# Attention output projection moved from the P bank to the O bank, with the attention loop on the tensor, scalar and vector engines reordered

A Trainium2 kernel in raw Bass, reviewed for correctness before it was run.

## The reference

~~~python
import numpy as np
import jax
import jax.numpy as jnp
def _softmax(x, axis=-1):
    return jax.nn.softmax(x, axis=axis)
def _gelu(x):
    return jax.nn.gelu(x, approximate=True)
def _silu(x):
    return jax.nn.silu(x)
def _sigmoid(x):
    return jax.nn.sigmoid(x)
def _layernorm(x, axis=-1, eps=1e-05):
    m = jnp.mean(x, axis=axis, keepdims=True)
    v = jnp.var(x, axis=axis, keepdims=True)
    return (x - m) / jnp.sqrt(v + eps)
def _scatter_add(tgt, idx, src, axis=0):
    return tgt.at[idx].add(src)
def _segment_sum(src, seg, n):
    return jax.ops.segment_sum(src, seg, n)
kernel_name = 'mk_cond_seq_d2_seqx_r8_354294'
def setup_inputs(seed: int=0):
    np.random.seed(seed)
    _w = jnp.asarray
    def _rec_inputs():
        import jax
        import jax.numpy as jnp
        _rk = jax.random.key(seed)
        x = -0.0002928 + 1 * jax.random.normal(jax.random.fold_in(_rk, 1), (16, 128, 128), jnp.float32)
        _lenS = 128 - jax.random.randint(jax.random.fold_in(_rk, 7), (16,), 0, max(1, 128 // 4) + 1, jnp.int32)
        _lenS2 = 128 - jax.random.randint(jax.random.fold_in(_rk, 8), (16,), 0, max(1, 128 // 4) + 1, jnp.int32)
        cond_1024 = 0.000887014 + 1.03683 * jax.random.normal(jax.random.fold_in(_rk, 11), (16, 128), jnp.float32)
        fside_BxSx3_0 = jax.random.uniform(jax.random.fold_in(_rk, 12), (16, 128, 3), jnp.float32, 0.0, 0.999943)
        return (x, cond_1024, fside_BxSx3_0)
    x, cond_1024, fside_BxSx3_0 = _rec_inputs()
    def _L0_cond_setup():
        import jax, jax.numpy as jnp
        import numpy as np
        HID = 128
        HEADS = 16
        HEAD_DIM = HID // HEADS
        ROPE_DIM = HEAD_DIM // 6 * 6
        HALF = ROPE_DIM // 3 // 2
        SWIGLU_HID = int(2 * (HID * 4) / 3)
        EPS = 1e-06
        THETA = 10000.0
        def rmsnorm(x, w, eps=EPS):
            xf = x.astype(jnp.float32)
            v = jnp.mean(xf * xf, axis=-1, keepdims=True)
            return w * (xf * jax.lax.rsqrt(v + eps)).astype(x.dtype)
        def modulate(x, shift, scale):
            return x * (1.0 + scale) + shift
        def rope_freqs():
            return 1.0 / THETA ** (jnp.arange(HALF, dtype=jnp.float32) / HALF)
        def apply_rope3d(q, k, positions):
            freqs = rope_freqs()
            ang = positions[..., :, None] * freqs
            ang = ang.reshape(ang.shape[0], ang.shape[1], -1)
            cos = jnp.cos(ang)[:, :, None, :]
            sin = jnp.sin(ang)[:, :, None, :]
            def rot(t):
                B, N, H, D = t.shape
                tr = t.reshape(B, N, H, D // 2, 2)
                t0, t1 = (tr[..., 0], tr[..., 1])
                out = jnp.stack([t0 * cos - t1 * sin, t0 * sin + t1 * cos], axis=-1)
                return out.reshape(B, N, H, D)
            return (rot(q), rot(k))
        key = jax.random.key(seed)
        ks = jax.random.split(key, 12)
        B, N = (2, 256)
        s = 0.02
        return {'x': jax.random.normal(ks[0], (B, N, HID), jnp.float32), 'c': jax.random.normal(ks[1], (B, HID), jnp.float32), 'positions': jax.random.uniform(ks[2], (B, N, 3), jnp.float32), 'norm1_w': jnp.ones((HID,), jnp.float32), 'qkv_w': jax.random.normal(ks[3], (3 * HID, HID), jnp.float32) * s, 'q_norm_w': jnp.ones((HEAD_DIM,), jnp.float32), 'k_norm_w': jnp.ones((HEAD_DIM,), jnp.float32), 'proj_w': jax.random.normal(ks[4], (HID, HID), jnp.float32) * s, 'proj_b': jnp.zeros((HID,), jnp.float32), 'norm2_w': jnp.ones((HID,), jnp.float32), 'w1': jax.random.normal(ks[5], (SWIGLU_HID, HID), jnp.float32) * s, 'w3': jax.random.normal(ks[6], (SWIGLU_HID, HID), jnp.float32) * s, 'w2': jax.random.normal(ks[7], (HID, SWIGLU_HID), jnp.float32) * s, 'ada_w': jax.random.normal(ks[8], (6 * HID, HID), jnp.float32) * s, 'ada_b': jnp.zeros((6 * HID,), jnp.float32)}
    _L0_cond_all = _L0_cond_setup()
    _L0_cond_in = {k: v for k, v in _L0_cond_all.items() if k in ('norm1_w', 'qkv_w', 'q_norm_w', 'k_norm_w', 'proj_w', 'proj_b', 'norm2_w', 'w1', 'w3', 'w2', 'ada_w', 'ada_b')}
    del _L0_cond_all
    def _L1_cond_setup():
        import jax, jax.numpy as jnp
        import numpy as np
        H = 16
        EPS = 1e-05
        def layer_norm(x, g, b):
            mu = jnp.mean(x, axis=-1, keepdims=True)
            var = jnp.var(x, axis=-1, keepdims=True)
            return (x - mu) * jax.lax.rsqrt(var + EPS) * g + b
        key = jax.random.key(seed)
        ks = jax.random.split(key, 8)
        B, T, D, TE = (4, 512, 128, 128)
        s = 0.02
        return {'x': jax.random.normal(ks[0], (B, T, D), jnp.float32), 'emb': jax.random.normal(ks[1], (B, 1, TE), jnp.float32), 'gate_msa': jax.random.normal(ks[2], (B, 1, D), jnp.float32), 'norm_g': jnp.ones((D,), jnp.float32), 'norm_b': jnp.zeros((D,), jnp.float32), 'Wq': jax.random.normal(ks[3], (D, D), jnp.float32) * s, 'bq': jnp.zeros((D,), jnp.float32), 'Wk': jax.random.normal(ks[4], (D, D), jnp.float32) * s, 'bk': jnp.zeros((D,), jnp.float32), 'Wv': jax.random.normal(ks[5], (D, D), jnp.float32) * s, 'bv': jnp.zeros((D,), jnp.float32), 'emb_W': jax.random.normal(ks[6], (TE, 2 * D), jnp.float32) * s, 'emb_b': jnp.zeros((2 * D,), jnp.float32), 'sn_g': jnp.ones((D,), jnp.float32), 'sn_b': jnp.zeros((D,), jnp.float32), 'out_W': jax.random.normal(ks[7], (D, D), jnp.float32) * s, 'out_b': jnp.zeros((D,), jnp.float32)}
    _L1_cond_all = _L1_cond_setup()
    _L1_cond_in = {k: v for k, v in _L1_cond_all.items() if k in ('norm_g', 'norm_b', 'Wq', 'bq', 'Wk', 'bk', 'Wv', 'bv', 'emb_W', 'emb_b', 'sn_g', 'sn_b', 'out_W', 'out_b')}
    del _L1_cond_all
    return {'x': x, 'cond_1024': cond_1024, 'fside_BxSx3_0': fside_BxSx3_0, 'L0_cond_norm1_w': _L0_cond_in['norm1_w'], 'L0_cond_qkv_w': _L0_cond_in['qkv_w'], 'L0_cond_q_norm_w': _L0_cond_in['q_norm_w'], 'L0_cond_k_norm_w': _L0_cond_in['k_norm_w'], 'L0_cond_proj_w': _L0_cond_in['proj_w'], 'L0_cond_proj_b': _L0_cond_in['proj_b'], 'L0_cond_norm2_w': _L0_cond_in['norm2_w'], 'L0_cond_w1': _L0_cond_in['w1'], 'L0_cond_w3': _L0_cond_in['w3'], 'L0_cond_w2': _L0_cond_in['w2'], 'L0_cond_ada_w': _L0_cond_in['ada_w'], 'L0_cond_ada_b': _L0_cond_in['ada_b'], 'L1_cond_norm_g': _L1_cond_in['norm_g'], 'L1_cond_norm_b': _L1_cond_in['norm_b'], 'L1_cond_Wq': _L1_cond_in['Wq'], 'L1_cond_bq': _L1_cond_in['bq'], 'L1_cond_Wk': _L1_cond_in['Wk'], 'L1_cond_bk': _L1_cond_in['bk'], 'L1_cond_Wv': _L1_cond_in['Wv'], 'L1_cond_bv': _L1_cond_in['bv'], 'L1_cond_emb_W': _L1_cond_in['emb_W'], 'L1_cond_emb_b': _L1_cond_in['emb_b'], 'L1_cond_sn_g': _L1_cond_in['sn_g'], 'L1_cond_sn_b': _L1_cond_in['sn_b'], 'L1_cond_out_W': _L1_cond_in['out_W'], 'L1_cond_out_b': _L1_cond_in['out_b']}
def reference(x, cond_1024, fside_BxSx3_0, L0_cond_norm1_w, L0_cond_qkv_w, L0_cond_q_norm_w, L0_cond_k_norm_w, L0_cond_proj_w, L0_cond_proj_b, L0_cond_norm2_w, L0_cond_w1, L0_cond_w3, L0_cond_w2, L0_cond_ada_w, L0_cond_ada_b, L1_cond_norm_g, L1_cond_norm_b, L1_cond_Wq, L1_cond_bq, L1_cond_Wk, L1_cond_bk, L1_cond_Wv, L1_cond_bv, L1_cond_emb_W, L1_cond_emb_b, L1_cond_sn_g, L1_cond_sn_b, L1_cond_out_W, L1_cond_out_b):
    import jax
    import jax.numpy as jnp
    def _L0_cond_ref(x, c, positions, norm1_w, qkv_w, q_norm_w, k_norm_w, proj_w, proj_b, norm2_w, w1, w3, w2, ada_w, ada_b):
        import jax, jax.numpy as jnp
        import numpy as np
        HID = 128
        HEADS = 16
        HEAD_DIM = HID // HEADS
        ROPE_DIM = HEAD_DIM // 6 * 6
        HALF = ROPE_DIM // 3 // 2
        SWIGLU_HID = int(2 * (HID * 4) / 3)
        EPS = 1e-06
        THETA = 10000.0
        def rmsnorm(x, w, eps=EPS):
            xf = x.astype(jnp.float32)
            v = jnp.mean(xf * xf, axis=-1, keepdims=True)
            return w * (xf * jax.lax.rsqrt(v + eps)).astype(x.dtype)
        def modulate(x, shift, scale):
            return x * (1.0 + scale) + shift
        def rope_freqs():
            return 1.0 / THETA ** (jnp.arange(HALF, dtype=jnp.float32) / HALF)
        def apply_rope3d(q, k, positions):
            freqs = rope_freqs()
            ang = positions[..., :, None] * freqs
            ang = ang.reshape(ang.shape[0], ang.shape[1], -1)
            cos = jnp.cos(ang)[:, :, None, :]
            sin = jnp.sin(ang)[:, :, None, :]
            def rot(t):
                B, N, H, D = t.shape
                tr = t.reshape(B, N, H, D // 2, 2)
                t0, t1 = (tr[..., 0], tr[..., 1])
                out = jnp.stack([t0 * cos - t1 * sin, t0 * sin + t1 * cos], axis=-1)
                return out.reshape(B, N, H, D)
            return (rot(q), rot(k))
        B, N, C = x.shape
        H, D = (HEADS, HEAD_DIM)
        mod = (c @ ada_w.T + ada_b)[:, None, :]
        sh_msa, sc_msa, g_msa, sh_mlp, sc_mlp, g_mlp = jnp.split(mod, 6, axis=-1)
        h = modulate(rmsnorm(x, norm1_w), sh_msa, sc_msa)
        qkv = (h @ qkv_w.T).reshape(B, N, 3, H, D)
        q, k, v = (qkv[:, :, 0], qkv[:, :, 1], qkv[:, :, 2])
        q = rmsnorm(q, q_norm_w)
        k = rmsnorm(k, k_norm_w)
        q_r, k_r = apply_rope3d(q[..., :ROPE_DIM], k[..., :ROPE_DIM], positions)
        q = jnp.concatenate([q_r, q[..., ROPE_DIM:]], axis=-1)
        k = jnp.concatenate([k_r, k[..., ROPE_DIM:]], axis=-1)
        scale = D ** (-0.5)
        attn = jnp.einsum('bnhd,bmhd->bhnm', q, k) * scale
        attn = jax.nn.softmax(attn, axis=-1)
        o = jnp.einsum('bhnm,bmhd->bnhd', attn, v).reshape(B, N, C)
        o = o @ proj_w.T + proj_b
        x = x + g_msa * o
        h2 = modulate(rmsnorm(x, norm2_w), sh_mlp, sc_mlp)
        ff = jax.nn.silu(h2 @ w1.T) * (h2 @ w3.T) @ w2.T
        x = x + g_mlp * ff
        return x
    def _L1_cond_ref(x, emb, gate_msa, norm_g, norm_b, Wq, bq, Wk, bk, Wv, bv, emb_W, emb_b, sn_g, sn_b, out_W, out_b):
        import jax, jax.numpy as jnp
        import numpy as np
        H = 16
        EPS = 1e-05
        def layer_norm(x, g, b):
            mu = jnp.mean(x, axis=-1, keepdims=True)
            var = jnp.var(x, axis=-1, keepdims=True)
            return (x - mu) * jax.lax.rsqrt(var + EPS) * g + b
        B, T, D = x.shape
        dh = D // H
        xn = layer_norm(x, norm_g, norm_b)
        q = (xn @ Wq + bq).reshape(B, T, H, dh)
        k = (xn @ Wk + bk).reshape(B, T, H, dh)
        v = (xn @ Wv + bv).reshape(B, T, H, dh)
        q = jax.nn.softmax(q, axis=-1)
        k = jax.nn.softmax(k, axis=1)
        ctx = jnp.einsum('bnhd,bnhl->bhdl', k, v)
        y = jnp.einsum('bnhd,bhdl->bnhl', q, ctx).reshape(B, T, D)
        emb_out = jax.nn.silu(emb) @ emb_W + emb_b
        scale, shift = jnp.split(emb_out, 2, axis=-1)
        h = layer_norm(y, sn_g, sn_b) * (1.0 + scale) + shift
        h = jax.nn.silu(h) @ out_W + out_b
        return x + gate_msa * h
    x = _L0_cond_ref(x, cond_1024, fside_BxSx3_0, L0_cond_norm1_w, L0_cond_qkv_w, L0_cond_q_norm_w, L0_cond_k_norm_w, L0_cond_proj_w, L0_cond_proj_b, L0_cond_norm2_w, L0_cond_w1, L0_cond_w3, L0_cond_w2, L0_cond_ada_w, L0_cond_ada_b)
    x = _L1_cond_ref(x, cond_1024[:, None, :], cond_1024[:, None, :], L1_cond_norm_g, L1_cond_norm_b, L1_cond_Wq, L1_cond_bq, L1_cond_Wk, L1_cond_bk, L1_cond_Wv, L1_cond_bv, L1_cond_emb_W, L1_cond_emb_b, L1_cond_sn_g, L1_cond_sn_b, L1_cond_out_W, L1_cond_out_b)
    return x
_drawn_inputs = setup_inputs
def setup_inputs(seed=0):
    import zlib
    import numpy as np
    out = dict(_drawn_inputs(seed))
    spreads = {'L0_cond_norm1_w': (1.0, 0.6),
     'L0_cond_q_norm_w': (1.0, 0.6),
     'L0_cond_k_norm_w': (1.0, 0.6),
     'L0_cond_proj_b': (0.0, 0.295),
     'L0_cond_norm2_w': (1.0, 0.6),
     'L0_cond_ada_b': (0.0, 0.714),
     'L1_cond_norm_g': (1.0, 0.6),
     'L1_cond_norm_b': (0.0, 0.8),
     'L1_cond_bq': (0.0, 2.0),
     'L1_cond_bk': (0.0, 2.0),
     'L1_cond_bv': (0.0, 0.8),
     'L1_cond_emb_b': (0.0, 2.0),
     'L1_cond_sn_g': (1.0, 0.6),
     'L1_cond_sn_b': (0.0, 2.0),
     'L1_cond_out_b': (0.0, 2.0)}
    factors = {'fside_BxSx3_0': 8.0,
     'L0_cond_qkv_w': 8.0,
     'L0_cond_proj_w': 8.0,
     'L0_cond_w1': 8.0,
     'L0_cond_w3': 8.0,
     'L0_cond_w2': 8.0,
     'L1_cond_Wq': 64.0,
     'L1_cond_Wk': 64.0,
     'L1_cond_Wv': 8.0,
     'L1_cond_emb_W': 8.0,
     'L1_cond_out_W': 5.228}
    for name, (base, spread) in spreads.items():
        noise = np.random.default_rng([zlib.crc32(name.encode()), seed]).standard_normal(out[name].shape)
        drawn = base * np.exp(spread * noise) if base else spread * noise
        out[name] = jnp.asarray(drawn.astype(out[name].dtype))
    for name, factor in factors.items():
        out[name] = (out[name] * factor).astype(out[name].dtype)
    return out
~~~

## The kernel before

This version passed the check below.

Parts that the change does not touch are left out, as marked.

~~~python
import math
import numpy as np
import concourse.bass as bass
from concourse import mybir
from concourse.alu_op_type import AluOpType as ALU
from contextlib import ExitStack
F32 = mybir.dt.float32
BF16 = mybir.dt.bfloat16
I32 = mybir.dt.int32
ACT = mybir.ActivationFunctionType
X_AXIS = mybir.AxisListType.X
B, T, D = 16, 128, 128
H = 16
DH = D // H
ROPE = DH // 6 * 6
AXES = ROPE // 2
FFN = int(2 * (4 * D) / 3)
FC = -(-FFN // 128)
LAST = FFN - (FC - 1) * 128
UNIT = 2
U = B // UNIT
PARTS3 = 3
ROWS3 = 32 * PARTS3
PADDED = 16
ROUNDS = 2
NC = 4
VSTEP = 32
VSIDE = 272
VCOLS = 544
NKB, NVP, NXS, NQK = 4, 8, 4, 4
EPS0, EPS1 = 1e-6, 1e-5
SCALE = DH ** -0.5
MAGIC = 0x5F3759DF
ROUND = 1.5 * 2.0 ** 23
TWO_PI_A = 6.28125
TWO_PI_B = float(np.float32(round((2 * math.pi - TWO_PI_A) * 2 ** 21) / 2 ** 21))
TWO_PI_C = 2 * math.pi - TWO_PI_A - TWO_PI_B
PI_BELOW = 3.1415925
A1, S1, A2, S2, A3, S3, NMOD = range(7)
R_ADA, R_N1, R_PB, R_N2, R_NG, R_NB, R_BK, R_EB, R_SG, R_SB, NROW = 0, 6, 7, 8, 9, 10, 11, 12, 14, 15, 16
FIRST_ROWS = 7
HEAD_B, MID_B, EARLY = 4, 8, 2
FIFTH6, FIVE4, THREE2 = -5.0 / 3.0, 1.25, 1.5
FRONT_B = 6
TBL = 4 * DH
LAST_A, LAST_POOL = B + 2, B + 1
C_UNITS = U + UNIT - 1
CD_STEPS = C_UNITS + 9
JOIN, DRAIN, JOINED = 2, U - 2, U - 2
# ... lines 50 to 65 left out
def dit_then_linear_attention(nc, x, cond, pos, norm1_w, qkv_w, q_norm_w, k_norm_w, proj_w, proj_b,
# ... lines 67 to 69 left out
    with ctx:
        def sb(name, shape, dt=F32):
            return ctx.enter_context(nc.sbuf_tensor(name, shape, dt))
        def sem(name):
            return ctx.enter_context(nc.semaphore(name))
# ... lines 75 to 197 left out
        scratch = nc.dram_tensor("gate_rows", (3, B, D), F32).ap()
# ... lines 199 to 207 left out
        bank = [ctx.enter_context(nc.psum_tensor(f"bank{i}", [128, 512], F32)) for i in range(8)]
        S_BANK, E_BANK, T_BANK, P_BANK, O_BANK, W_BANK = (0, 1), (2, 3), 4, 5, 6, 7
        GU_BANK, F_BANK, X_BANK = (0, 1, 4), (2, 3), 7
        XC_BANK, QV_BANK, K_BANK, KT_BANK, CTX_BANK, QT_BANK, Y_BANK, XD_BANK, OUT_BANK = 7, 5, 6, 0, 1, 4, 2, 3, 0
# ... lines 212 to 336 left out
        NEWT, SEED, EARLY_NEWT = 10, 3, 7
        N_FIRST, N_SMALL, N_W, N_REST = 16 * 3, 16 * 8, 16 * 5, 16 * 8
        N_CONSTS = 10
        N_ROPE, N_ROPE_V = 8, 4
# ... lines 341 to 376 left out
        def blocks_gpsimd(g, start=None):
# ... lines 378 to 427 left out
            for t in c_range():
# ... lines 429 to 451 left out
                if is_part(u):
                    g.wait_ge(c_rstd, min(u + 1, U))
                    wait(g, c_xsT, u - 1)
                    q.tensor_tensor(xs3[u % 2][:, 0:c_size(u), :], x2[:, c_rows(u), :], rstd2[:, c_rows(u)].unsqueeze(2).to_broadcast([128, c_size(u), D]), ALU.mult).then_inc(c_xs, 1)
# ... lines 456 to 553 left out
        def blocks_vector(v, start=None):
# ... lines 555 to 607 left out
            def c_step(t):
# ... lines 609 to 670 left out
                if is_part(u):
                    v.wait_ge(c_k, u + 1)
                    n = c_size(u)
                    q.tensor_reduce(kmax[:, 0:n], bank[K_BANK][:, 0:n * T].rearrange("p (u t) -> p u t", t=T),
                                    X_AXIS, ALU.max, negate=True).then_inc(c_km, 1)
                u = t - 2
                if is_part(u):
# ... lines 678 to 713 left out
        def blocks_tensor(e, start=None):
# ... lines 715 to 724 left out
            def hidden(t, p, c):
                u = t + 1
                if is_unit(u):
# ... lines 728 to 734 left out
                    q.matmul(bank[GU_BANK[c]][:, 0:UNIT * T], w1T[:, c * 128:c * 128 + 128], flat(hT2[1 - p]), start=True, stop=True)
                    q.matmul(bank[GU_BANK[c]][:, UNIT * T:], w3T[:, c * 128:c * 128 + 128], flat(hT2[1 - p]), start=True,
                             stop=True).then_inc(b_gu, 1)
            def back(t, c):
                if is_unit(t):
# ... lines 740 to 775 left out
            def c_step(t):
                u = t - 3
                if is_part(u):
# ... lines 779 to 783 left out
                    for j in range(c_size(u)):
                        last = q.matmul(bank[CTX_BANK][:, j * (D + 1):(j + 1) * (D + 1)], kxT[u % 2][:, j, :],
                                        qvb[u % 2][:, j, D:2 * D + 1], start=True, stop=True)
                    last.then_inc(c_ctx, 1)
                u = t - 5
# ... lines 789 to 801 left out
                if is_part(u):
                    hold_clock(t, 2 if t < C_UNITS + 3 else 4)
                    e.wait_ge(d_hs, u + 1)
                    if u == 0:
                        e.wait_ge(pv_a, A_OUTW)
                    e.wait_ge(c_kxT, min(u + 4, C_UNITS))
                    for j in range(c_size(u)):
                        dst = bank[OUT_BANK][:, j * D:(j + 1) * D]
                        q.matmul(dst, hs[u % 2][:, j * T:(j + 1) * T], outw[:, :], start=True, stop=False)
                        last = q.matmul(dst, share[:, :], bias_parts[:, 2 * D:], start=False, stop=True)
                    last.then_inc(d_op, 1)
                u = t
                if is_part(u):
                    e.wait_ge(c_xs, u + 1)
                    if u == 0:
                        e.wait_ge(b_hT, U)
                    wait(e, c_hT, u)
                    turned_part(u, bank[XC_BANK], lambda j: xs3[u % 2][:, j, :], c_xsT)
                u = t - 1
                if is_part(u):
                    e.wait_ge(c_hT, u + 1)
                    if u == 0:
                        e.wait_ge(s_on, B)
                        e.wait_ge(pv_v, V_DONE)
                    wait(e, c_kx, u)
                    n = c_size(u)
                    q.matmul(bank[K_BANK][:, 0:n * T], linc[:, 2, :], flat(hT3[u % 2])[:, 0:n * T], start=True, stop=True).then_inc(c_k, 1)
                u = t - 3
                if is_part(u):
                    e.wait_ge(c_qxT, u + 1)
                    e.wait_ge(c_cx, u + 1)
                    wait(e, c_y, u)
                    if u == 0:
                        e.wait_ge(b_fg, U)
                    for j in range(c_size(u)):
                        last = q.matmul(bank[Y_BANK][:, j * D:(j + 1) * D], qxT[u % 2][:, j, :], cx[u % 2][:, j, :], start=True, stop=True)
                    last.then_inc(c_yp, 1)
                u = t - 2
                if is_part(u):
                    hold_clock(t, 4)
                    e.wait_ge(c_kx, u + 1)
# ... lines 843 to 848 left out
                if is_part(u):
# ... lines 850 to 854 left out
                    for j in range(c_size(u)):
                        dst = bank[QV_BANK][:, j * 2 * D:(j + 1) * 2 * D]
                        q.matmul(dst, hT3[u % 2][:, j, :], linc[:, 0:2, :].rearrange("p c f -> p (c f)"), start=True, stop=False)
                        last = q.matmul(dst, share[:, :], bias_parts[:, 0:2 * D], start=False, stop=True)
                    last.then_inc(c_qv, 1)
            for t in range(start, U):
# ... lines 861 to 867 left out
        def _(sp):
# ... lines 869 to 895 left out
            sp.dma_start(gate[:, :, :], cond.partition_broadcast(128)).then_inc(ld_gate, 16)
            sp.wait_ge(pv_a, A_ROWS)
            sp.dma_start(scratch.rearrange("c b f -> b c f"), rows[:, :, :]).then_inc(ld_rows, 16)
            sp.wait_ge(ld_rows, 16)
            sp.dma_start(g1_rows[:, :, :], scratch[0, :, :].partition_broadcast(128)).then_inc(ld_g1, 16)
            sp.dma_start(bias1_rows[:, :, :], scratch[1, :, :].partition_broadcast(128)).then_inc(ld_gb1, 16)
            sp.wait_ge(pv_a, A_SQUARES)
            sp.dma_start(g2_rows[:, :, :], scratch[2, :, :].partition_broadcast(128)).then_inc(ld_g2, 16)
            for u in range(C_UNITS):
# ... lines 905 to 908 left out
        def _(g):
# ... lines 910 to 956 left out
            values_seeded(NVP // 2)
            g.wait_ge(pv_a, A_SIN)
            rope_part(g, q, 1, pv_g)
            def input_normed(b):
                if not is_seq(b):
                    return
                if b == MID_B:
                    g.wait_ge(pv_a, A_SQUARES)
                    q.tensor_scalar(ms[:, MID_B:], ms[:, MID_B:], 1.0, EPS0, ALU.mult, ALU.add).then_inc(p_ms, 1)
                    g.wait_ge(p_ms, 1)
# ... lines 967 to 1055 left out
            def input_biased(b):
                if not is_seq(b):
                    return
                g.wait_ge(ld_gb1, 16)
                g.wait_ge(pv_a, A_SQUARES)
                g.wait_ge(s_xs, b + 1)
                q.tensor_tensor(xin[:, b, :], xin[:, b, :], bias1_rows[:, b, :], ALU.add).then_inc(s_xb, 1)
# ... lines 1063 to 1084 left out
        def _(a):
# ... lines 1086 to 1093 left out
            a.wait_ge(ld_head, 16)
            q.activation(big[:, 0:HEAD_B, :], xin[:, 0:HEAD_B, :], ACT.Square).then_inc(pv_a, 1)
            a.wait_ge(pt, P_QKV)
            q.activation(qkvT[:, :], bank[3][:, 0:3 * D], ACT.Copy).then_inc(pv_a, 1)
            def first_modulations():
                a.wait_ge(pt, P_ADA)
                q.activation(adaT[:, 2 * D:6 * D], bank[2][:, :], ACT.Copy).then_inc(pv_a, 1)
            def angles():
                a.wait_ge(pv_v, V_ANG)
                q.activation(sincos[:, :, :, :].rearrange("p s b c -> p (s b c)"),
                             ang[:, :, :].rearrange("p s n -> p (s n)"), ACT.Sin).then_inc(pv_a, 1)
            def input_squares(rows, sm):
                a.wait_ge(sm, 16)
                q.activation(big[:, rows, :], xin[:, rows, :], ACT.Square).then_inc(pv_a, 1)
            def silu_input():
                a.wait_ge(pv_v, V_COND)
                q.activation(ctanh[:, :], condT[:, :], ACT.Tanh, scale=0.5).then_inc(pv_a, 1)
            def weights(made, src, dst, scale):
                a.wait_ge(pt, made)
                q.activation(dst, src, ACT.Copy, scale=scale).then_inc(pv_a, 1)
            def mod(b, col):
                return mods[:, b, col:col + 1]
# ... lines 1116 to 1128 left out
            def modulated_input(b):
# ... lines 1130 to 1133 left out
                q.activation(hT[b % 2][:, :], front_bank(b)[:, 0:T], ACT.Identity, bias=mod(b, S1), scale=mod(b, A1)).then_inc(s_hT, 1)
            def queries_and_max(b):
                if not is_seq(b):
                    return
                a.wait_ge(s_tp, b + 1)
                wait(a, s_e0, ROUNDS * (b - 1))
                wait(a, s_e1, ROUNDS * (b - 1))
                q.activation(qTm[b % 2][:, :, :].rearrange("p f t -> p (f t)"), bank[P_BANK][:, 0:2 * T], ACT.Copy).then_inc(s_qTm, 1)
            def squares(b):
                if not is_seq(b):
# ... lines 1144 to 1153 left out
            def values(b):
# ... lines 1155 to 1161 left out
                q.activation(spread, front_bank(b)[:, 384:512].rearrange("p (i a d) -> p i a d", i=8, a=2), ACT.Copy).then_inc(s_v, 1)
            def attended(b):
                if not is_seq(b):
                    return
                a.wait_ge(s_oTp, b + 1)
                wait(a, s_proj, b)
                q.activation(oT[:, :], bank[P_BANK][:, 256:384], ACT.Copy).then_inc(s_oT, 1)
            def summed(b):
                if not is_seq(b):
                    return
                a.wait_ge(s_o, ROUNDS * (b + 1))
                wait(a, s_oq, b)
                q.activation(oT4[:, :], bank[O_BANK][:, 0:2 * T], ACT.Copy).then_inc(s_oT4, 1)
            def front(b):
                modulated_input(b)
# ... lines 1177 to 1179 left out
            def square_sums_of_rows():
                a.wait_ge(ld_x, 16)
                for b in range(MID_B, B):
                    q.activation(big[:, b, :], xin[:, b, :], ACT.Square, scale=D ** -0.5, accum_out=ms[:, b:b + 1]).then_inc(pv_a, 1)
            def input_normed(b):
                a.wait_ge(p_rstd, 2)
# ... lines 1186 to 1218 left out
            modulated_input(4)
            weights(P_W1, bank[P_BANK][:, 0:FC * 128], w1T[:, :], 1.0)
            squares(4)
            queries_keys(4)
            values(4)
            modulated_input(5)
            keys_and_queries(1)
            weights(P_W3, bank[P_BANK][:, 0:FC * 128], w3T[:, :], 1.0)
            squares(5)
            queries_keys(5)
            values(5)
            silu_input()
            a.wait_ge(pv_v, V_MODR)
            q.activation(gbias[:, :], modr[:, 2, :], ACT.Identity, scale=par[:, R_PB:R_PB + 1]).then_inc(pv_a, 1)
            queries_and_max(0)
            input_normed(6)
            input_normed(7)
            weights(P_W2, bank[P_BANK][:, 0:FC * 128], w2T[:, :, :].rearrange("p c f -> p (c f)"), 0.5)
            weights(P_W2, bank[P_BANK][:, FC * 128:FC * 128 + 128], projT[:, :], 1.0)
            a.wait_ge(pt, P_ROWS)
            q.activation(rows[:, :, :].rearrange("b c f -> b (c f)"), bank[O_BANK][0:B, 0:3 * D], ACT.Copy).then_inc(pv_a, 1)
            square_sums_of_rows()
            b_first, b_input, b_rest = blocks_scalar(a)
            for t in range(LAST_A):
                exp(t, 0, 1)
                exp(t, 0, 0)
                if t == B - 1:
                    b_first(t - B)
                if t >= B:
                    b_first(t - B)
                if t >= B - 2:
                    b_input(t - B, t % 2)
                modulated_input(t + 6)
                exp(t, 1, 0)
                exp(t, 1, 1)
                queries_and_max(t + 1)
                squares(t + 6)
                queries_keys(t + 6)
                if t >= B - 1:
                    b_rest(t - B)
                attended(t - 1)
                summed(t)
                values(t + 6)
                spread_of(t - 2)
                if t == B - 6:
                    a.wait_ge(ld_rest, N_REST)
                    q.activation(outw[:, :], outw_n[:, :], ACT.Copy, scale=0.5).then_inc(pv_a, 1)
            blocks_scalar(a, 2)
        @block.vector
        def _(v):
            q = nc.vector
            n = 0
            def count(ins):
                nonlocal n
                n += 1
                ins.then_inc(pv_v, 1)
            def did(ins):
                count(ins)
                v.wait_ge(pv_v, n)
# ... lines 1278 to 1292 left out
            def mean_squares(rows, ready, done):
                v.wait_ge(pv_a, ready)
                did(q.tensor_reduce(ms[:, rows], big[:, rows, :], X_AXIS, ALU.add))
                did(q.tensor_scalar(ms[:, rows], ms[:, rows], 1.0 / D, EPS0, ALU.mult, ALU.add))
# ... lines 1297 to 1319 left out
            did(q.scalar_tensor_tensor(r1, r0, -1.0, r0, ALU.mult, ALU.max))
            count(q.tensor_scalar(r0, r0, PI_BELOW, -PI_BELOW, ALU.min, ALU.max))
            did(q.tensor_scalar(r1, r1, -1.0, math.pi / 2, ALU.mult, ALU.add))
            did(q.tensor_scalar(r2, r0, -1.0, None, ALU.mult))
# ... lines 1324 to 1336 left out
            def style():
                v.wait_ge(pv_a, A_TANH)
                did(q.scalar_tensor_tensor(csilu[:, :], ctanh[:, :], 1.0, condT[:, :], ALU.add, ALU.mult))
                did(q.tensor_scalar(csilu[:, :], csilu[:, :], 0.5, None, ALU.mult))
# ... lines 1341 to 1363 left out
            def rowmax(b, r, i):
# ... lines 1365 to 1369 left out
                q.tensor_reduce(out_, score_bank(b, r, i)[:, :].rearrange("p (f a t) -> p f a t", f=2, a=2), X_AXIS, ALU.max,
                                negate=True).then_inc(s_max, 1)
            def sums(b):
                return bank[O_BANK][:, 2 * T:4 * T].rearrange("p (h w) -> p h w", w=PADDED)
            def reciprocals(b):
                if not is_seq(b):
                    return
                v.wait_ge(s_oq, b + 1)
                q.reciprocal(rsum[:, :], sums(b)[:, :, DH]).then_inc(s_rec, 1)
            def attended(b):
                if not is_seq(b):
                    return
                v.wait_ge(s_rec, b + 1)
                wait(v, s_oTp, b)
                q.tensor_tensor(o[:, :, :], sums(b)[:, :, 0:DH], rsum[:, :].unsqueeze(2).to_broadcast([128, H, DH]),
                                ALU.mult).then_inc(s_on, 1)
            def keys_apart(b):
                if not is_seq(b):
                    return
                v.wait_ge(s_tq, b + 1)
                wait(v, s_e0, ROUNDS * (b - NKB + 1))
                wait(v, s_e1, ROUNDS * (b - NKB + 1))
                q.tensor_tensor(kBD[b % NKB][:, :, :, :],
                                bank[T_BANK][:, 2 * T:4 * T].rearrange("p (f t) -> p f t", f=2).unsqueeze(2).to_broadcast([128, 2, 2, T]),
                                pmask[:, :].unsqueeze(1).unsqueeze(3).to_broadcast([128, 2, 2, T]), ALU.mult)
            def queries(b):
                if not is_seq(b):
                    return
                q.tensor_scalar(qTs[b % 2][:, :, :].rearrange("p f t -> p (f t)"), bank[T_BANK][:, 0:2 * T], rowmask[:, 0:1], None,
                                ALU.mult).then_inc(s_kq, 1)
            def after_attention(b):
                if not is_seq(b):
                    return
                v.wait_ge(s_proj, b + 1)
                if b == 0:
                    v.wait_ge(ld_g1, 16)
                q.tensor_tensor(x1g[:, :], bank[P_BANK][:, 384:512], g1_rows[:, b, :], ALU.mult).then_inc(s_x1g, 1)
                v.wait_ge(s_x1g, b + 1)
                v.wait_ge(s_xb, b + 1)
                q.tensor_tensor(x1[:, b, :], x1g[:, :], xin[:, b, :], ALU.add).then_inc(s_x1, 1)
            def square_sums(b):
                if not is_seq(b):
                    return
                v.wait_ge(s_sq, b + 1)
                q.tensor_reduce(nms[b // 2 % 2][:, b % 2, :], sq[b % 2][:, :, :], X_AXIS, ALU.add).then_inc(s_ss, 1)
            def seeds(b):
                if not is_seq(b) or b % 2 == 0:
                    return
                j = b // 2
                m_, s_, y_ = nms[j % 2][:, :, :], ns[j % 2][:, :, :], ny[j % 2][:, :, :]
                v.wait_ge(s_ss, b + 1)
                wait(v, s_newton, NEWT * (j - 2))
                q.tensor_scalar(s_, m_, 0.5 / DH, 0.5 * EPS0, ALU.mult, ALU.add).then_inc(s_sd, 1)
                v.wait_ge(s_sd, SEED * j + 1)
                q.tensor_scalar(m_.bitcast(I32), s_.bitcast(I32), 1, None, ALU.logical_shift_right).then_inc(s_sd, 1)
# ... lines 1425 to 1444 left out
            def early_normed(b):
                v.wait_ge(s_ad, b + 1)
                q.tensor_tensor(qkpad[b % NKB][:, :, :, :].rearrange("p s h d -> p (s h) d")[:, :, 0:DH], rot[b % 2][:, :, :],
                                ny[0][:, b, :].unsqueeze(2).to_broadcast([128, 2 * H, DH]), ALU.mult).then_inc(h_nm, 1)
            v.wait_ge(pv_a, A_SIN)
            rope_part(v, q, 0, rope_v)
            square_sums(0)
# ... lines 1452 to 1462 left out
            seeds(3)
            rowmax(0, 0, 0)
            rowmax(0, 0, 1)
            rowmax(0, 1, 0)
            rowmax(0, 1, 1)
            rowmax(1, 0, 0)
            rowmax(1, 0, 1)
            square_sums(4)
            rowmax(1, 1, 0)
            rowmax(1, 1, 1)
            keys_apart(2)
            queries(2)
            square_sums(5)
            seeds(5)
            b_fed, b_first, b_rest = blocks_vector(v)
            for t in range(LAST_A):
                rowmax(t + 2, 0, 0)
                rowmax(t + 2, 0, 1)
                if t < B:
                    after_attention(t - 2)
                reciprocals(t - 1)
                keys_apart(t + 3)
                queries(t + 3)
                attended(t - 1)
                if t == B - 1:
                    b_first(t - B)
                if t >= B:
                    after_attention(t - 2)
                rowmax(t + 2, 1, 0)
                rowmax(t + 2, 1, 1)
                square_sums(t + 6)
                seeds(t + 6)
                if t == B - 1:
                    b_rest(t - B)
                if t >= B:
                    b_first(t - B)
                    b_fed(t - B)
                    b_rest(t - B)
                if t == 0:
                    gates()
                if t == B - 8:
                    style()
                if t == B - 3:
                    biases()
                if t == B - 2:
                    centred()
            blocks_vector(v, 2)
        @block.tensor
        def _(e):
# ... lines 1512 to 1521 left out
            e.wait_ge(ld_qkw, 32)
            q.matmul(bank[4][:, 64:64 + 2 * DH], ones[:, :], qkw_row[:, :], start=True, stop=True)
            e.wait_ge(pv_v, V_ADA1)
            for c in range(2):
                last = q.matmul(bank[4][:, c * B:(c + 1) * B], adaT[:, c * 128:c * 128 + 128], condT[:, :], start=True, stop=True)
            last.then_inc(pt, 1)
            e.wait_ge(ld_qkv, 16)
# ... lines 1529 to 1536 left out
            def prepare_modulations():
                e.wait_ge(pv_a, A_ADA)
                for c in range(2, 6):
                    last = q.matmul(bank[1][:, (c - 2) * B:(c - 1) * B], adaT[:, c * 128:c * 128 + 128], condT[:, :],
                                    start=True, stop=True)
                last.then_inc(pt, 1)
                e.wait_ge(ld_small, N_SMALL)
                q.transpose(bank[1][:, 64:64 + NROW - FIRST_ROWS], params_b[:, :],
                            ident[0:NROW - FIRST_ROWS, 0:NROW - FIRST_ROWS]).then_inc(pt, 1)
            def prepare_hidden(src):
                e.wait_ge(ld_w, N_W)
                for c in range(FC):
                    last = q.transpose(bank[P_BANK][:, c * 128:c * 128 + 128], src[:, c, :], ident[:, :])
                last.then_inc(pt, 1)
            def prepare_outputs():
                for c in range(FC):
                    q.transpose(bank[P_BANK][:, c * 128:c * 128 + 128], w2_n[:, c * 128:c * 128 + 128], ident[:, :])
                e.wait_ge(ld_proj, 32)
                q.transpose(bank[P_BANK][:, FC * 128:FC * 128 + 128], proj_n[:, :], ident[:, :]).then_inc(pt, 1)
            def modulation_rows():
                e.wait_ge(pv_a, A_GB)
                e.wait_ge(s_v, FRONT_B)
                for k, src in enumerate((modr[:, 2, :], gbias[:, :], modr[:, 5, :])):
                    last = q.transpose(bank[O_BANK][0:B, k * D:(k + 1) * D], src, ident[:, :])
                last.then_inc(pt, 1)
            def prepare_biases(part):
                if part == 0:
# ... lines 1564 to 1566 left out
                    e.wait_ge(consts, 5)
                    q.matmul(bank[W_BANK][:, 0:2 * D], nbb[:, :], lin_n[:, 0:2, :].rearrange("p c f -> p (c f)"), start=True, stop=False)
                if part == 1:
                    q.matmul(bank[W_BANK][:, 0:2 * D], ones[:, :], bqv[:, 0:2 * D], start=False, stop=True)
                if part == 2:
                    q.matmul(bank[W_BANK][:, 2 * D:3 * D], ones[:, :], bqv[:, 2 * D:], start=True, stop=True)
                    q.matmul(bank[W_BANK][:, 3 * D + 2 * B:3 * D + 2 * B + 1], lin_n[:, 2, :], nbb[:, 0:1], start=True, stop=True)
                    for c in range(2):
                        last = q.matmul(bank[W_BANK][:, 3 * D + c * B:3 * D + (c + 1) * B], emb_n[:, c * 128:c * 128 + 128], csilu[:, :],
                                        start=True, stop=True)
                    last.then_inc(pt, 1)
            def prepare_centred():
                e.wait_ge(s_kq, B)
                q.matmul(bank[T_BANK][:, 0:3 * D], centre[:, :], lin[:, :, :].rearrange("p c f -> p (c f)"), start=True,
                         stop=True).then_inc(pt, 1)
            def early_scores(b, rs):
                for f in range(2):
                    for r in rs:
                        for i in range(2):
                            row = 32 * (2 * (1 - r) + i)
                            rows = slice(row, row + 32)
                            last = q.matmul(score_bank(b, r, i)[:, f * 2 * T:(f + 1) * 2 * T], qTs[b % 2][rows, f, :],
                                            kBD[b % NKB][rows, f, :, :].rearrange("p a t -> p (a t)"), start=True, stop=True)
                            if f == 1:
                                last.then_inc(scored(b, r, i)[0], 1)
            def round_(t, r):
# ... lines 1593 to 1601 left out
                for f in range(2):
                    if is_seq(b):
                        for i in range(2):
                            row = 32 * (2 * (1 - r) + i)
                            rows = slice(row, row + 32)
                            last = q.matmul(bank[S_BANK[i]][:, f * 2 * T:(f + 1) * 2 * T], qTs[b % 2][rows, f, :],
                                            kBD[b % NKB][rows, f, :, :].rearrange("p a t -> p (a t)"), start=True, stop=True)
                            if f == 1:
                                last.then_inc((s_s0, s_s1)[i], 1)
                    if is_seq(t):
                        for k in range(2):
                            for i in range(2):
                                row = 32 * (2 * r + i)
                                rows = slice(row, row + 32)
                                last = q.matmul(bank[E_BANK[i]][:, (2 * f + k) * T:(2 * f + k + 1) * T], kBD[t % NKB][rows, f, k, :],
                                                qTm[t % 2][rows, f, :], start=True, stop=True)
                                if f == 1 and k == 1:
                                    last.then_inc((s_e0, s_e1)[i], 1)
            def projection(b):
                if not is_seq(b):
                    return
                e.wait_ge(s_oT, b + 1)
                wait(e, s_x1g, b)
                q.matmul(bank[P_BANK][:, 384:512], oT[:, :], projT[:, :], start=True, stop=True).then_inc(s_proj, 1)
            def token_major(b):
                if not is_seq(b):
                    return
                e.wait_ge(s_oT4, b + 1)
                for r in range(2):
                    last = q.transpose(bank[O_BANK][:, (2 + r) * T:(3 + r) * T], oT4[:, r * T:(r + 1) * T], ident[:, :])
                last.then_inc(s_oq, 1)
            def halves(dst, at_, b, s):
                for f in range(2):
                    last = q.transpose(dst[:, at_ + f * T:at_ + (f + 1) * T],
                                       qkpad[b % NKB][:, s, 8 * f:8 * f + 8, :].rearrange("p h d -> p (h d)"), ident[:, :])
                return last
            def queries_and_keys(b):
                if not is_seq(b):
                    return
                if b == 0:
                    e.wait_ge(h_nm, 1)
                else:
                    e.wait_ge(s_nm, b)
                wait(e, s_kq, b)
                halves(bank[T_BANK], 2 * T, b, 1)
                halves(bank[T_BANK], 0, b, 0).then_inc(s_tq, 1)
            def input_turned(b):
                if not is_seq(b):
                    return
                e.wait_ge(s_xs, b + 1)
                wait(e, s_v, b - 1 if b < FRONT_B else b)
                q.transpose(front_bank(b)[:, 0:T], xs[b % NXS][:, :], ident[:, :]).then_inc(s_xsT, 1)
            def queries_keys_values(b):
                if not is_seq(b):
                    return
                e.wait_ge(s_hT, b + 1)
                q.matmul(front_bank(b)[:, 128:512], hT[b % 2][:, :], qkvT[:, :], start=True, stop=True).then_inc(s_qkv, 1)
            def queries_and_max(b):
                if not is_seq(b):
                    return
                e.wait_ge(s_max, NC * (b + 1))
                wait(e, s_x1g, b - 2)
                halves(bank[P_BANK], 0, b, 0).then_inc(s_tp, 1)
            def weighted_values(b, r):
                if not is_seq(b):
                    return
                e.wait_ge(s_p, NC * b + 2 * r + 2)
                if r == 0:
                    e.wait_ge(s_v, max(b + 1, FRONT_B))
                    wait(e, s_on, b)
                    if b == 0:
                        e.wait_ge(pv_a, A_ROWS)
                for k in range(2):
                    for c in range(4):
                        f, i = c // 2, c % 2
                        pair_ = 4 * f + 2 * r + i
                        col = k * 8 * VSTEP + pair_ * VSTEP
                        last = q.matmul(bank[O_BANK][32 * c:32 * c + 32, r * T:(r + 1) * T], vpad[b % NVP][:, col:col + VSTEP],
                                        probs[2 * r + i][:, f, k, :], start=k == 0, stop=k == 1)
                last.then_inc(s_o, 1)
            def attended(b):
                if not is_seq(b):
                    return
                e.wait_ge(s_on, b + 1)
                wait(e, s_qTm, min(b + 3, B))
                if b >= B - 2:
                    e.wait_ge(s_x1g, b)
                q.transpose(bank[P_BANK][:, 256:384], o[:, :, :].rearrange("p h d -> p (h d)"), ident[:, :]).then_inc(s_oTp, 1)
            input_turned(0)
            input_turned(1)
            e.wait_ge(pv_a, A_QKV)
            queries_keys_values(0)
            queries_keys_values(1)
            input_turned(2)
            first_modulations()
            input_turned(3)
            queries_keys_values(2)
            queries_keys_values(3)
            prepare_modulations()
            prepare_hidden(w1_n)
            input_turned(4)
            queries_and_keys(0)
            queries_keys_values(4)
            input_turned(5)
            e.wait_ge(s_kq, 1)
            e.wait_ge(pv_v, V_MODR)
            early_scores(0, (0, 1))
            queries_and_keys(1)
            e.wait_ge(pv_a, A_W1)
            prepare_hidden(w3_n)
            queries_keys_values(5)
            e.wait_ge(s_kq, 2)
            e.wait_ge(s_max, 2)
            early_scores(1, (0,))
            e.wait_ge(pv_a, A_W3)
            queries_and_max(0)
            e.wait_ge(s_max, 4)
            early_scores(1, (1,))
            queries_and_keys(2)
            e.wait_ge(s_qTm, 1)
            prepare_outputs()
            modulation_rows()
            b_first, b_input, b_rest = blocks_tensor(e)
            for t in range(LAST_A):
                round_(t, 0)
                if t == B - 1:
                    b_first(t - B, t % 2)
                    b_input(t - B, t % 2)
                projection(t - 2)
                token_major(t - 1)
                if t >= B:
                    b_first(t - B, t % 2)
                queries_and_keys(t + 3)
                input_turned(t + 6)
                if B - 6 <= t < B - 3:
                    prepare_biases(t - (B - 6))
                if t == B - 3:
                    prepare_centred()
                if t == B - 2:
                    b_input(t - B, t % 2)
                round_(t, 1)
                queries_keys_values(t + 6)
                if t >= B - 6:
                    weighted_values(t, 0)
                if t == 0:
                    e.wait_ge(pv_a, A_DONE)
                queries_and_max(t + 1)
                if t < B - 6:
                    weighted_values(t, 0)
                if t == B - 1:
                    b_rest(t - B, t % 2)
                weighted_values(t, 1)
                if t >= B:
                    b_input(t - B, t % 2)
                    b_rest(t - B, t % 2)
                attended(t - 1)
            blocks_tensor(e, 2)
_INS = ['x', 'cond_1024', 'fside_BxSx3_0', 'L0_cond_norm1_w', 'L0_cond_qkv_w', 'L0_cond_q_norm_w', 'L0_cond_k_norm_w',
        'L0_cond_proj_w', 'L0_cond_proj_b', 'L0_cond_norm2_w', 'L0_cond_w1', 'L0_cond_w3', 'L0_cond_w2', 'L0_cond_ada_w',
        'L0_cond_ada_b', 'L1_cond_norm_g', 'L1_cond_norm_b', 'L1_cond_Wq', 'L1_cond_bq', 'L1_cond_Wk', 'L1_cond_bk',
        'L1_cond_Wv', 'L1_cond_bv', 'L1_cond_emb_W', 'L1_cond_emb_b', 'L1_cond_sn_g', 'L1_cond_sn_b', 'L1_cond_out_W',
        'L1_cond_out_b']
def kernel(**inputs):
    import numpy as _np
    import concourse.bacc as _bacc
    from concourse import mybir as _mybir
    from concourse.bass_utils import run_bass_kernel_spmd as _run
    nc = _bacc.Bacc("TRN2", target_bir_lowering=False, num_devices=1)
    arrays, args = {}, []
    for name in _INS:
        a = _np.ascontiguousarray(inputs[name])
        arrays[f"in_{name}_dram"] = a
        args.append(nc.dram_tensor(f"in_{name}_dram", a.shape, _mybir.dt.from_np(a.dtype), kind="ExternalInput").ap())
    args.append(nc.dram_tensor("out_0_dram", (B, T, D), _mybir.dt.float32, kind="ExternalOutput").ap())
# ... lines 1776 to 1779 left out
~~~

## The change

The output projection now lands in columns 0:D of `O_BANK`, which are free once `summed` has copied the weighted values out, instead of sharing `P_BANK` with the query transposes and the attended transpose. This lets the query-and-max transposes and their copy run earlier in each trip, and lets the attended transpose and its copy run before the weighted values. On the vector engine, `after_attention` is split into `gated_projection`, which empties the bank early, and the residual add, which moves off the critical path. Waits are moved to match the new owner of each bank, including the first use of `K_BANK`, which is the same physical bank 6.

~~~diff
--- before.py
+++ after.py
@@ -820,9 +820,9 @@
                 u = t - 1
                 if is_part(u):
                     e.wait_ge(c_hT, u + 1)
                     if u == 0:
-                        e.wait_ge(s_on, B)
+                        e.wait_ge(s_x1g, B)
                         e.wait_ge(pv_v, V_DONE)
                     wait(e, c_kx, u)
                     n = c_size(u)
                     q.matmul(bank[K_BANK][:, 0:n * T], linc[:, 2, :], flat(hT3[u % 2])[:, 0:n * T], start=True, stop=True).then_inc(c_k, 1)
@@ -1247,17 +1247,19 @@
                 if t >= B:
                     b_first(t - B)
                 if t >= B - 2:
                     b_input(t - B, t % 2)
+                queries_and_max(t + 1)
                 modulated_input(t + 6)
                 exp(t, 1, 0)
                 exp(t, 1, 1)
-                queries_and_max(t + 1)
+                if t < B - 1:
+                    attended(t - 1)
                 squares(t + 6)
                 queries_keys(t + 6)
                 if t >= B - 1:
                     b_rest(t - B)
-                attended(t - 1)
+                    attended(t - 1)
                 summed(t)
                 values(t + 6)
                 spread_of(t - 2)
                 if t == B - 6:
@@ -1396,15 +1398,19 @@
                 if not is_seq(b):
                     return
                 q.tensor_scalar(qTs[b % 2][:, :, :].rearrange("p f t -> p (f t)"), bank[T_BANK][:, 0:2 * T], rowmask[:, 0:1], None,
                                 ALU.mult).then_inc(s_kq, 1)
-            def after_attention(b):
+            def gated_projection(b):
                 if not is_seq(b):
                     return
                 v.wait_ge(s_proj, b + 1)
+                v.wait_ge(s_oq, min(b + 2, B))
                 if b == 0:
                     v.wait_ge(ld_g1, 16)
-                q.tensor_tensor(x1g[:, :], bank[P_BANK][:, 384:512], g1_rows[:, b, :], ALU.mult).then_inc(s_x1g, 1)
+                q.tensor_tensor(x1g[:, :], bank[O_BANK][:, 0:D], g1_rows[:, b, :], ALU.mult).then_inc(s_x1g, 1)
+            def after_attention(b):
+                if not is_seq(b):
+                    return
                 v.wait_ge(s_x1g, b + 1)
                 v.wait_ge(s_xb, b + 1)
                 q.tensor_tensor(x1[:, b, :], x1g[:, :], xin[:, b, :], ALU.add).then_inc(s_x1, 1)
             def square_sums(b):
@@ -1477,20 +1483,18 @@
             b_fed, b_first, b_rest = blocks_vector(v)
             for t in range(LAST_A):
                 rowmax(t + 2, 0, 0)
                 rowmax(t + 2, 0, 1)
-                if t < B:
-                    after_attention(t - 2)
                 reciprocals(t - 1)
+                gated_projection(t - 2)
+                attended(t - 1)
                 keys_apart(t + 3)
                 queries(t + 3)
-                attended(t - 1)
                 if t == B - 1:
                     b_first(t - B)
-                if t >= B:
-                    after_attention(t - 2)
                 rowmax(t + 2, 1, 0)
                 rowmax(t + 2, 1, 1)
+                after_attention(t - 2)
                 square_sums(t + 6)
                 seeds(t + 6)
                 if t == B - 1:
                     b_rest(t - B)
@@ -1620,10 +1624,11 @@
             def projection(b):
                 if not is_seq(b):
                     return
                 e.wait_ge(s_oT, b + 1)
+                e.wait_ge(s_oT4, min(b + 2, B))
                 wait(e, s_x1g, b)
-                q.matmul(bank[P_BANK][:, 384:512], oT[:, :], projT[:, :], start=True, stop=True).then_inc(s_proj, 1)
+                q.matmul(bank[O_BANK][:, 0:D], oT[:, :], projT[:, :], start=True, stop=True).then_inc(s_proj, 1)
             def token_major(b):
                 if not is_seq(b):
                     return
                 e.wait_ge(s_oT4, b + 1)
@@ -1659,17 +1664,18 @@
             def queries_and_max(b):
                 if not is_seq(b):
                     return
                 e.wait_ge(s_max, NC * (b + 1))
-                wait(e, s_x1g, b - 2)
+                wait(e, s_oT, b - 2)
                 halves(bank[P_BANK], 0, b, 0).then_inc(s_tp, 1)
             def weighted_values(b, r):
                 if not is_seq(b):
                     return
                 e.wait_ge(s_p, NC * b + 2 * r + 2)
                 if r == 0:
                     e.wait_ge(s_v, max(b + 1, FRONT_B))
                     wait(e, s_on, b)
+                    wait(e, s_x1g, b - 1)
                     if b == 0:
                         e.wait_ge(pv_a, A_ROWS)
                 for k in range(2):
                     for c in range(4):
@@ -1683,10 +1689,8 @@
                 if not is_seq(b):
                     return
                 e.wait_ge(s_on, b + 1)
                 wait(e, s_qTm, min(b + 3, B))
-                if b >= B - 2:
-                    e.wait_ge(s_x1g, b)
                 q.transpose(bank[P_BANK][:, 256:384], o[:, :, :].rearrange("p h d -> p (h d)"), ident[:, :]).then_inc(s_oTp, 1)
             input_turned(0)
             input_turned(1)
             e.wait_ge(pv_a, A_QKV)
@@ -1723,15 +1727,18 @@
             modulation_rows()
             b_first, b_input, b_rest = blocks_tensor(e)
             for t in range(LAST_A):
                 round_(t, 0)
+                projection(t - 2)
+                token_major(t - 1)
                 if t == B - 1:
                     b_first(t - B, t % 2)
                     b_input(t - B, t % 2)
-                projection(t - 2)
-                token_major(t - 1)
                 if t >= B:
                     b_first(t - B, t % 2)
+                if t == 0:
+                    e.wait_ge(pv_a, A_DONE)
+                queries_and_max(t + 1)
                 queries_and_keys(t + 3)
                 input_turned(t + 6)
                 if B - 6 <= t < B - 3:
                     prepare_biases(t - (B - 6))
@@ -1740,22 +1747,18 @@
                 if t == B - 2:
                     b_input(t - B, t % 2)
                 round_(t, 1)
                 queries_keys_values(t + 6)
-                if t >= B - 6:
-                    weighted_values(t, 0)
-                if t == 0:
-                    e.wait_ge(pv_a, A_DONE)
-                queries_and_max(t + 1)
-                if t < B - 6:
-                    weighted_values(t, 0)
+                if t < B:
+                    attended(t - 1)
+                weighted_values(t, 0)
                 if t == B - 1:
                     b_rest(t - B, t % 2)
                 weighted_values(t, 1)
                 if t >= B:
                     b_input(t - B, t % 2)
                     b_rest(t - B, t % 2)
-                attended(t - 1)
+                    attended(t - 1)
             blocks_tensor(e, 2)
 _INS = ['x', 'cond_1024', 'fside_BxSx3_0', 'L0_cond_norm1_w', 'L0_cond_qkv_w', 'L0_cond_q_norm_w', 'L0_cond_k_norm_w',
         'L0_cond_proj_w', 'L0_cond_proj_b', 'L0_cond_norm2_w', 'L0_cond_w1', 'L0_cond_w3', 'L0_cond_w2', 'L0_cond_ada_w',
         'L0_cond_ada_b', 'L1_cond_norm_g', 'L1_cond_norm_b', 'L1_cond_Wq', 'L1_cond_bq', 'L1_cond_Wk', 'L1_cond_bk',
~~~

## The check

The check is the build for the chip, then a run in the instruction-level simulator with its race detector on. The run must end, and the outputs must be finite and agree with the reference within bounds. The ways it can end:

A. it passes
B. a data race: two accesses to the same memory (SBUF, PSUM or DRAM) that nothing orders, a PSUM bank conflict among them
C. a semaphore race: a wait that different increments can meet, or an increment or clear that is not ordered with a wait and can change what the wait sees
D. deadlock or hang: instructions wait on each other for ever, whether the build finds the cycle, the simulator stops, or the run times out
E. NaN or inf turns up in an output or on the way
F. wrong values: finite, but they differ from the reference by more than the check allows
G. a read of memory that was never written or still holds another tile's data, or an access out of bounds
H. the build refuses the kernel: no space, an operand or instruction that the hardware rules do not allow, or a check of the builder such as low-precision accumulation
I. the chip stops the program with an error

## The review, before the run

The highest risk is PSUM bank 6 (`O_BANK`, later `K_BANK`). It now has three kinds of PE writer, and both ACT and DVE read it. In trip t the order is as follows.

- `projection(t-2)` overwrites columns 0:128, which held `weighted_values(t-1, 0)`. `e.wait_ge(s_oT4, min(b + 2, B))` with b = t-2 requires t copies, so `summed(t-1)` has finished reading.
- Earlier DVE reads are also closed. `s_oT >= t-1` implies the transpose of `o` for t-2, which waited for `s_on >= t-1`. `wait(e, s_x1g, b)` covers `gated_projection(t-3)`.
- `token_major(t-1)` writes columns 256:512 next on the same engine. The DVE read in `gated_projection` waits for both `s_proj >= b+1` and `s_oq >= min(b+2, B)`, so PE is not writing the bank during that read.
- `weighted_values(t, 0)` reuses the bank. `wait(e, s_on, b)` covers `attended(t-1)`, and the new `wait(e, s_x1g, b - 1)` covers `gated_projection(t-2)`. `summed(t)` on ACT comes after `s_o`, so ACT and DVE do not meet in the bank.
- Ends: at t=16, `projection(14)` needs `s_oT4 >= 16`, given by `summed(15)` at ACT t=15. At t=17, `projection(15)` needs `s_oT >= 16`, and that copy follows `s_on >= 16`. `gated_projection(15)` needs `s_oq >= 16`, which is the clamped value.
- `K_BANK`: `s_x1g >= B` covers the last DVE read. PE already waited for `s_on >= 16` in `attended(15)` and for `s_oT4 >= 16`. The wait is reachable because `c_step(0)` already waits for `b_hT >= U`, after the loop's projections.

Bank 5 (`P_BANK`) now has only ACT readers in the loop.
- `queries_and_max(t+1)` on PE waits for `s_oT >= t-1`, so the last attended copy is out. The previous query copy must be finished before `round_(t, 0)` can use `qTm[t % 2]`. That also covers t=1, where no earlier `attended` wait exists.
- `attended(t-1)` waits for `s_qTm >= min(t+2, 16)`. Removing its `s_x1g` wait is right, since DVE no longer reads this bank.
- At t=0 the `A_DONE` wait moves earlier. The ACT work it counts lies in the ACT prologue, ahead of the first `exp`, so it remains reachable.

Deadlock, trip t:
- PE `queries_and_max(t+1)` needs `s_max >= 4(t+2)`, which is DVE trip t-1, and ACT trip t-1. ACT's earlier `queries_and_max(t+1)` then needs only `round_(t,0)`, `projection` and `token_major` before it on PE.
- `queries_keys_values(t+6)` needs `modulated_input(t+6)`, which follows that copy.
- PE `attended(t-1)` needs DVE `attended(t-1)`, whose inputs PE has already issued.
- ACT `attended(t-1)` precedes `squares`, and its PE producer precedes `weighted_values`. No cycle results.
- At t=15, PE runs `projection(13)` and `token_major(14)` before `b_first(-1)`. Their inputs come from ACT and DVE trip 14. ACT keeps `b_rest(-1)` before `attended(14)`.

Other buffers:
- `x1g` is read by the add before the next write, on the same in-order engine, as before. The RAW is covered by `v.wait_ge(s_x1g, b + 1)`.
- `oT`, `oT4` and `o` keep their `s_proj`, `s_oq` and `s_oTp` guards. `qTm` keeps `s_e0`/`s_e1 >= 2t`.
- Accumulation groups: the projection is one start/stop matmul, issued after both weighted-value groups have stopped. The Trainium skill's PSUM page says a start clears written bits and not data, so the projection survives `token_major`.
- Shapes and arithmetic are unchanged.

The least trusted place is DVE trip 15. There `b_first(-1)` now precedes `after_attention(13)`, and the body of `b_first` is not shown. It serves unit 0, sequences 0 and 1, whose residuals were finished many trips earlier, so it should not need `s_x1 >= 14`.

Chances: A 86%, B 5%, C 1%, D 5%, E 0.5%, F 1.5%, G 0.5%, H 0.4%, I 0.1%.

Forecast: A

## The result

The version failed with a data race.

~~~text
RaceCondition: Single-core race (core 0)
WRITE(x1g) without proper synchronization with prior op READ(x1g) which is DVE instruction #107, but this WRITE is only synchronized with DVE instructions through #106.
Prior Instruction I-1971 : DVE TensorTensor wait:S[s_xb]>=1 out=[dt.float32@x1_set:[[2048, 128], [1, 128]]] in=[dt.float32@x1g_set:[[128, 128], [1, 128]], dt.float32@xin_set:[[2048, 128], [1, 128]]] op=AluOpType.add  update:S[s_x1]++1
Current Instruction I-1982 : DVE TensorTensor wait:S[s_oq]>=3 out=[dt.float32@x1g_set:[[128, 128], [1, 128]]] in=[dt.float32@bank6_set:[[512, 128], [1, 128]], dt.float32@x2_set+128:[[2048, 128], [1, 128]]] op=AluOpType.mult  update:S[s_x1g]++1
~~~

## The repair

A later version passed the same check. Against the failing version:

~~~diff
--- before.py
+++ after.py
@@ -1246,24 +1246,25 @@
                     b_first(t - B)
                 if t >= B:
                     b_first(t - B)
                 if t >= B - 2:
                     b_input(t - B, t % 2)
                 queries_and_max(t + 1)
                 modulated_input(t + 6)
                 exp(t, 1, 0)
                 exp(t, 1, 1)
-                if t < B - 1:
+                if t < B:
                     attended(t - 1)
                 squares(t + 6)
                 queries_keys(t + 6)
                 if t >= B - 1:
                     b_rest(t - B)
+                if t >= B:
                     attended(t - 1)
                 summed(t)
                 values(t + 6)
                 spread_of(t - 2)
                 if t == B - 6:
                     a.wait_ge(ld_rest, N_REST)
                     q.activation(outw[:, :], outw_n[:, :], ACT.Copy, scale=0.5).then_inc(pv_a, 1)
             blocks_scalar(a, 2)
         @block.vector
@@ -1398,18 +1399,19 @@
                 if not is_seq(b):
                     return
                 q.tensor_scalar(qTs[b % 2][:, :, :].rearrange("p f t -> p (f t)"), bank[T_BANK][:, 0:2 * T], rowmask[:, 0:1], None,
                                 ALU.mult).then_inc(s_kq, 1)
             def gated_projection(b):
                 if not is_seq(b):
                     return
                 v.wait_ge(s_proj, b + 1)
                 v.wait_ge(s_oq, min(b + 2, B))
+                wait(v, s_x1, b)
                 if b == 0:
                     v.wait_ge(ld_g1, 16)
                 q.tensor_tensor(x1g[:, :], bank[O_BANK][:, 0:D], g1_rows[:, b, :], ALU.mult).then_inc(s_x1g, 1)
             def after_attention(b):
                 if not is_seq(b):
                     return
                 v.wait_ge(s_x1g, b + 1)
                 v.wait_ge(s_xb, b + 1)
                 q.tensor_tensor(x1[:, b, :], x1g[:, :], xin[:, b, :], ALU.add).then_inc(s_x1, 1)
~~~

## Which parts matter

Each of these was run through the same check:

- only the part of the repair at lines 1255 to 1255 (from `if t < B - 1:`) of the failing version: failed with a data race, as before
- only the part of the repair at lines 1261 to 1261 (from `attended(t - 1)`) of the failing version: failed with a data race, as before
- only the part of the repair at lines 1407 to 1407 (from `if b == 0:`) of the failing version: passed the check

## Why

The racing buffer is `x1g`. There is one tile for all sequences. `gated_projection(b)` writes it, `after_attention(b)` reads it in the add, and `gated_projection(b + 1)` overwrites it. All three run on DVE.

**The two instructions.** The prior instruction is the add with `wait:S[s_xb]>=1`. `after_attention` waits for `s_xb >= b + 1`, so b = 0, which runs in trip t = 2. The current instruction is the multiply with `wait:S[s_oq]>=3`. `min(b + 2, B)` is 3 for b = 1, which runs in trip t = 3. Its second input starts at offset +128, which fits row 1 of `g1_rows`. So the second write of `x1g` is not ordered after the first read of it.

**What ordered them before.** For t < B, old trip t ran the multiply and add of b = t-2 first and `attended(t-1)` later. That `attended` increments `s_on`. PE `attended` waits for `s_on`, ACT copies `oT`, PE `projection(t-1)` waits for `s_oT`, and the next multiply waits for `s_proj`. The chain began at a DVE instruction issued after the add, so it also carried the add. No line shown made the next multiply wait on the add itself.

**What the change did.** The order in a trip is now:
- `gated_projection(t - 2)`
- `attended(t - 1)`
- `keys_apart` and `queries`
- the last two `rowmax`
- `after_attention(t - 2)`

The add now comes after the `s_on` increment that feeds the next `s_proj`. In trip 3, `s_proj >= 2` goes back to `attended(1)`, issued in trip 2 before the add of b = 0. `gated_projection` itself waits only on `s_proj`, `s_oq` and, once, `ld_g1`; none of these follows the add.

After the add in trip 2 come `square_sums(8)` and `seeds(8)`, and `seeds` returns for an even b. In an odd trip up to t = 9 it would run `v.wait_ge(s_ss, b + 1)` on a reduction issued after the add, and so order the add by accident. Trip 2 has no such wait.

The tool says the write is ordered only through #106 while the read is #107. The code just before the add is `rowmax(4, 1, 1)`, which would fit if the wait order of `round_` reaches back to it. Those waits are in lines left out, so the exact route to #106 is not settled.

**The repair.** `wait(v, s_x1, b)` in `gated_projection` removes the race. `s_x1` is incremented once by each add. For b = 1 the multiply therefore waits until the add of b = 0 has completed, and the same holds for every later b. This is a real order on the exact read, and so a cure. It cannot block itself, since the add of b-1 stands one trip earlier on the same engine.

The runs of parts decide this. The part at line 1407, where that wait is inserted before `if b == 0:`, passed alone. The two parts at lines 1255 and 1261 each failed with a data race, as before, when applied alone. Together they only move ACT's `attended(14)` in trip t = 15 ahead of `b_rest(-1)`, and have nothing to do with the fault. The runs do not show what they gain.

## On a chip

Probably only the checker objects, though no run on a chip is shown. The Trainium skill's "VectorE: DVE Perf Modes" page measures stale same-engine reads after a write only close behind the writer, and says that one intervening DVE op removes them; it gives no measurement for a write after a read. Here `square_sums(8)`, two `rowmax` calls and `reciprocals(2)` stand between the read and the overwrite, so harm is unlikely, but nothing shown guarantees it.

## The review in hindsight

The review looked at the right buffer and cleared it: "`x1g` is read by the add before the next write, on the same in-order engine, as before." Two things in that line were not checked.

The first is that program order on DVE counts as an order. The kernel itself says otherwise: `v.wait_ge(s_x1g, b + 1)` stands between two DVE instructions, and `did` makes DVE wait on its own `pv_v`. The review accepted such a wait for the read after the write, but asked for none for the write after the read.

The second is "as before". The old order came from the add standing ahead of `attended(t-1)`, whose `s_on` led round through PE and ACT to `s_proj`. The change moved the add behind both `attended(t - 1)` and the last `rowmax` calls. Listing the waits of `gated_projection(1)` and asking which DVE increment each goes back to would have shown that none of the visible chains includes the add of b = 0. Trip 2 also calls `seeds(8)`, which returns at once.

The least trust went to `b_first` in trip 15 instead. The bank 6 and bank 5 arguments were not contradicted by the run, and the repair left those waits alone.

## What to carry to other kernels

When a change splits a step in two, or moves one half past other instructions, work out again the order between the reader of a single buffer and its next writer, even if both sit on one engine. In a kernel with hand-written semaphores, that order may come only from a chain through other engines, starting at an increment issued after the read. If the read moves behind that increment, the chain no longer carries it. Waiting on the reader's own completion semaphore before the overwrite, as `wait(v, s_x1, b)` does, orders that read before that write without depending on where other work stands; any other reader of the buffer needs its own check.
